# A change to a kernel

A Trainium2 kernel in Tile. Each change is traced through the code before it is run; then its result is given, and at the end why.

## The kernel

This version passes the check below. Lines that stand in the diff are not repeated here, as marked.

~~~python
from collections import deque
from contextlib import ExitStack
import concourse.bass as bass
import concourse.tile as tile
from concourse import mybir
# ... lines 6 to 11 stand in the diff
PSUM = bass.MemoryType.PSUM
P = 128
LN_EPS = 1e-5
EPS = 1e-6
NH = 16
# ... lines 17 to 22 stand in the diff
    ctx: ExitStack,
    tc: tile.TileContext,
    x: bass.AP,
    W_attn: bass.AP,
    b_attn: bass.AP,
    W_proj: bass.AP,
    b_proj: bass.AP,
    score_gain: bass.AP,
    gate_w: bass.AP,
    gate_b: bass.AP,
    w1: bass.AP,
    b1: bass.AP,
    w2: bass.AP,
    b2: bass.AP,
    wg: bass.AP,
    bg: bass.AP,
    w3: bass.AP,
    b3: bass.AP,
    out: bass.AP,
):
    nc = tc.nc
    B, T, C = x.shape
    E, _, F = w1.shape
    NT = B * T
    TB = T // P
    NTB = NT // P
# ... lines 49 to 59 stand in the diff
    ident = const.tile([P, P], F32, name="ident")
    make_identity(nc, ident)
    causal = const.tile([P, CH], F32, name="causal")
    nc.gpsimd.memset(causal, 1.0)
    nc.gpsimd.affine_select(
        out=causal, in_=causal, compare_op=ALU.is_ge, fill=0.0,
        base=0, pattern=[[1, CH]], channel_multiplier=-1,
    )
    hmask = const.tile([P, NH], F32, name="hmask")
    nc.gpsimd.memset(hmask, 1.0)
    for base, step in ((0, -D), (D - 1, D)):
        nc.gpsimd.affine_select(
            out=hmask, in_=hmask, compare_op=ALU.is_ge, fill=0.0,
            base=base, pattern=[[step, NH]], channel_multiplier=1 if step < 0 else -1,
        )
    rmask = const.tile([P, NR], F32, name="rmask")
    nc.vector.tensor_reduce(rmask, hmask.rearrange("p (g r) -> p r g", r=NR), AX.X, ALU.add)
    first = const.tile([P, E], F32, name="first")
    for e in range(E):
# ... lines 79 to 89 stand in the diff
    nc.scalar.dma_start(bp, b_proj.partition_broadcast(P))
    gain = const.tile([P, 1], F32, name="gain")
    nc.scalar.dma_start(gain, score_gain.partition_broadcast(P))
    gb = const.tile([P, E], F32, name="gb")
    nc.scalar.dma_start(gb, gate_b.partition_broadcast(P))
    Wp = const.tile([P, C], F32, name="Wp")
    nc.scalar.dma_start(Wp, W_proj)
    gw = const.tile([P, E], F32, name="gw")
# ... lines 98 to 142 stand in the diff
            for i in range(TB):
                nc.vector.bn_stats(st[:, i, :], xt[:, t0 + i, :])
                nc.vector.bn_aggr(mv[:, i, :], st[:, i, :])
            rstd = ln.tile([P, TB], F32, tag="rstd", name=f"rstd_{b}")
# ... lines 147 to 181 stand in the diff
            nc.vector.tensor_reduce(kmean, ksum, AX.X, ALU.add)
            nc.vector.tensor_scalar_mul(kmean, kmean, 1.0 / T)
            nc.vector.tensor_scalar(kT, kT, kmean, None, ALU.subtract)
            rotate(kR, kT)
            km[b], kmR[b] = [], []
            for to, src, tag in ((km[b], kT, "n"), (kmR[b], kR, "r")):
                for r in range(NR):
                    m = kpool.tile([P, T], F32, tag="km", name=f"km{tag}_{b}_{r}")
                    nc.scalar.activation(m, src, AF.Copy, scale=rmask[:, r : r + 1])
                    to.append(m)
            V[b] = vpool.tile([P, TB, VW], F32, tag="V", name=f"V_{b}")
            nc.gpsimd.memset(V[b], 1.0)
# ... lines 194 to 202 stand in the diff
                    nc.vector.tensor_tensor(
                        V[b][:, c * CB + i, : NH * (D + 1)].rearrange("p (h e) -> p h e", e=D + 1)[:, :, 0:D],
                        pv[:, i * P : (i + 1) * P].rearrange("p (h d) -> p h d", d=D),
                        bv.rearrange("p (h d) -> p h d", d=D),
                        ALU.add,
                    )
        chunks = [(b, c) for b in range(B) for c in range(NC)]
        def pass1():
            n_tiles = 0
            for b, c in chunks:
                a = small.tile([P, CB, NH], F32, tag="asum", name=f"asum_{b}_{c}")
                for i in range(CB):
                    q = slice((c * CB + i) * P, (c * CB + i + 1) * P)
                    for r in range(NR):
                        for g0 in range(2):
                            tiles = [pair(f"s1_{n_tiles + m}") for m in range(2)]
                            for m, g in enumerate((g0, g0 + 2)):
                                for k in range(NC):
                                    w = g if k == 0 else g ^ 1
                                    rows = slice(32 * w, 32 * w + 32)
                                    keys = km[b][r] if k == 0 else kmR[b][r]
                                    nc.tensor.matmul(
                                        tiles[m][:, k, :],
                                        (qT[b] if k == 0 else qR[b])[rows, q],
                                        keys[rows, k * CH : (k + 1) * CH],
                                        start=True, stop=True,
                                    )
                            for m, g in enumerate((g0, g0 + 2)):
                                h = g * NR + r
                                to = a[:, i, h : h + 1]
                                t = tiles[m].rearrange("p k n -> p (k n)")
                                if n_tiles % 3 == 2:
                                    nc.scalar.activation(t, t, AF.Abs, accum_out=to)
                                else:
                                    nc.vector.tensor_reduce(to, t, AX.X, ALU.add, apply_absolute_value=True)
                                n_tiles += 1
                        if (i, r) == (CB - 1, NR - 1):
                            scaled_queries(b, c, a)
                        yield
        scaled = set()
        qS = {}
        def scaled_queries(b, c, a):
            mad = small.tile([P, CB, NH], F32, tag="mad", name=f"mad_{b}_{c}")
            nc.vector.tensor_scalar(mad, a, 1.0 / T, EPS, ALU.mult, ALU.add)
            nc.vector.reciprocal(mad, mad)
            f = small.tile([P, CB, NH, D], F32, tag="f", name=f"f_{b}_{c}", bufs=1)
            nc.vector.tensor_scalar_mul(
                f.rearrange("p i h d -> p (i h) d"),
                mad.rearrange("p i h -> p (i h)").unsqueeze(2).to_broadcast([P, CB * NH, D]),
                gain,
            )
            pf = bank(f"pf_{b}_{c}")
            for i in range(CB):
                nc.tensor.transpose(
                    pf[:, i * P : (i + 1) * P], f[:, i, :, :].rearrange("p h d -> p (h d)"), ident
                )
            qS[b, c] = small.tile([P, CH], F32, tag="qS", name=f"qS_{b}_{c}")
            nc.vector.tensor_tensor(qS[b, c], pf, qT[b][:, c * CH : (c + 1) * CH], ALU.mult)
            scaled.add((b, c))
        later = deque()
        clock = [0]
        def after(steps, fn):
            later.append((clock[0] + steps, fn))
        def tick():
            clock[0] += 1
            for _ in range(len(later)):
                due, fn = later.popleft()
                if due <= clock[0]:
                    fn()
                else:
                    later.append((due, fn))
        def values(b, c, r, jg, us):
            acc = bank(f"av_{b}_{c}_{r}_{jg}")
            for dj in range(CB):
                off = dj * P if jg == c else 0
                for g in range(4):
                    h0 = (g * NR + r) * (D + 1)
                    nc.tensor.matmul(
                        acc[32 * g : 32 * g + 32, off:CH],
                        V[b][:, jg * CB + dj, h0 : h0 + 32],
                        us[dj][g // 2][:, g % 2, : CH - off],
                        start=(dj == 0), stop=(dj == CB - 1),
                    )
            if jg == 0:
                ys[b, c, r] = small.tile([P, CH], F32, tag="ys", name=f"ys_{b}_{c}_{r}")
                nc.scalar.copy(ys[b, c, r], acc)
            else:
                nc.vector.tensor_tensor(ys[b, c, r], acc, ys[b, c, r], ALU.add)
            if jg == c:
                after(1, lambda: normalize(b, c, r))
        def normalize(b, c, r):
            pt = bank(f"py_{b}_{c}_{r}").rearrange("p (i g e) -> p i g e", i=CB, g=4)
            y = ys.pop((b, c, r))
            for i in range(CB):
                nc.tensor.transpose(
                    pt[:, i, :, :].rearrange("p g e -> p (g e)"), y[:, i * P : (i + 1) * P], ident
                )
            rs = small.tile([P, CB, 4], F32, tag="rs", name=f"rs_{b}_{c}_{r}")
            nc.vector.tensor_scalar_add(rs, pt[:, :, :, D], EPS)
            nc.vector.reciprocal(rs, rs)
            if r == 0:
                yt[b, c] = small.tile([P, CB, C], F32, tag="yt", name=f"yt_{b}_{c}")
            nc.vector.tensor_tensor(
                yt[b, c].rearrange("p i (g q d) -> p i g q d", g=4, q=NR)[:, :, :, r, :],
                pt[:, :, :, 0:D],
                rs.unsqueeze(3).to_broadcast([P, CB, 4, D]),
                ALU.mult,
            )
# ... lines 311 to 328 stand in the diff
            for b, c in chunks:
                for r in range(NR):
                    for jg in range(c + 1):
                        us = []
                        for dj in range(CB):
                            j = jg * CB + dj
                            off = dj * P if jg == c else 0
                            w = CH - off
                            yield (b, c), w
                            us.append([])
                            tiles = [pair(f"s2_{n_tiles + m}") for m in range(2)]
                            for g in range(4):
                                rows = slice(32 * g, 32 * g + 32)
                                nc.tensor.matmul(
                                    tiles[g // 2][:, g % 2, off:CH],
                                    km[b][r][rows, j * P : (j + 1) * P],
                                    qS[b, c][rows, off:CH],
                                    start=True, stop=True,
                                )
                            for m in range(2):
                                t = tiles[m][:, :, off:CH]
                                u = upool.tile([P, 2, CH], F32, tag="u", name=f"u_{n_tiles}")
                                uw = u[:, :, :w]
                                if jg == c:
                                    nc.vector.scalar_tensor_tensor(
                                        uw, t, 0.0, causal[:, :w].unsqueeze(1).to_broadcast([P, 2, w]),
                                        ALU.max, ALU.mult,
                                    )
                                else:
                                    nc.scalar.activation(uw, t, AF.Relu)
                                nc.scalar.activation(uw, uw, AF.Square)
                                if not tail[0]:
                                    nc.gpsimd.tensor_tensor(uw, uw, uw, ALU.mult)
                                elif n_tiles % 4:
                                    nc.vector.tensor_tensor(uw, uw, uw, ALU.mult)
                                else:
# ... lines 365 to 383 stand in the diff
                prepare(n // PER_B + 1)
            while w is not None and done + w <= (n - LAG) / N1 * W2 and unit in scaled:
# ... lines 386 to 513 stand in the diff
    "L0_ffn_wg", "L0_ffn_bg", "L0_ffn_w3", "L0_ffn_b3",
]
_OUTS = [((4, 1024, 128), "float32")]
def kernel(**inputs):
    import numpy as _np
    import concourse.bacc as _bacc
    import concourse.tile as _tile
    from concourse import mybir as _mybir
    from concourse.bass_utils import run_bass_kernel_spmd as _run
    nc = _bacc.Bacc("TRN2", target_bir_lowering=False, num_devices=1)
    arrays, args = {}, []
    for name in _INS:
        a = _np.ascontiguousarray(inputs[name])
        arrays[f"in_{name}_dram"] = a
        args.append(nc.dram_tensor(f"in_{name}_dram", a.shape, _mybir.dt.from_np(a.dtype), kind="ExternalInput").ap())
    for i, (shape, dtype) in enumerate(_OUTS):
        dt = _mybir.dt.from_np(_np.dtype(dtype))
        args.append(nc.dram_tensor(f"out_{i}_dram", shape, dt, kind="ExternalOutput").ap())
    with _tile.TileContext(nc) as tc:
        layer_kernel(tc, *args)
    r = _run(nc, [arrays], core_ids=[0])
    got = tuple(r.results[0][f"out_{i}_dram"] for i in range(len(_OUTS)))
    return got[0]
~~~

## The check

Each version is built for the chip and then run in the instruction-level simulator with its race detector on. The run must end, and the outputs must be finite and agree with the reference within bounds. A version can fail by a data race, a semaphore race, a deadlock, NaN or inf, wrong values, a read of memory that it has not written, or a refusal by the build. The simulator fills memory that was never written with NaN and refuses most reads of bytes that still belong to an earlier tile. Tile gives a tile its slot at its first write; tiles of one tag take their slots in the order in which the code first writes them, while other ready work may be reordered; a deadlock over slots is found when the kernel is built.

## Change 1, to the kernel above

~~~diff
--- before.py
+++ after.py
@@ -6,6 +6,8 @@
 from concourse.masks import make_identity
 from concourse._compat import with_exitstack
 F32 = mybir.dt.float32
+I32 = mybir.dt.int32
+U32 = mybir.dt.uint32
 AF = mybir.ActivationFunctionType
 ALU = mybir.AluOpType
 AX = mybir.AxisListType
@@ -17,6 +19,7 @@
 D = 8
 NR = 4
 CH = 512
+TS = 256
 VW = NH * (D + 1) + 24
 @with_exitstack
 def layer_kernel(
@@ -49,11 +52,12 @@
     NC = T // CH
     CB = CH // P
     FB = F // P
+    SB = TS // P
+    N_TILES = (2 * NT + E * (TS - 1)) // TS
     xf = x.flatten_outer_dims().rearrange("(n p) c -> p n c", p=P)
     of = out.flatten_outer_dims().rearrange("(n p) c -> p n c", p=P)
     const = ctx.enter_context(tc.tile_pool(name="const", bufs=1))
     xt = const.tile([P, NTB, C], F32, name="xt")
-    xnT = const.tile([P, NT], F32, name="xnT")
     half = TB // 2
     for i in range(2):
         nc.sync.dma_start(xt[:, i * half : (i + 1) * half, :], xf[:, i * half : (i + 1) * half, :])
@@ -79,11 +83,8 @@
         nc.gpsimd.memset(first[:, e : e + 1], float(E - e))
     Wa = const.tile([P, 3 * C], F32, name="Wa")
     nc.scalar.dma_start(Wa, W_attn)
-    NB = E * FB
-    rows = const.tile([3 * NB + 3, P], F32, name="rows")
-    for i, b in enumerate((b1, b2, bg)):
-        nc.scalar.dma_start(rows[i * NB : (i + 1) * NB, :], b.rearrange("e (f p) -> (e f) p", p=P))
-    nc.scalar.dma_start(rows[3 * NB : 3 * NB + 3, :], b_attn.rearrange("(j p) -> j p", p=P))
+    rows = const.tile([3, P], F32, name="rows")
+    nc.scalar.dma_start(rows, b_attn.rearrange("(j p) -> j p", p=P))
     bv = const.tile([P, C], F32, name="bv")
     nc.scalar.dma_start(bv, b_attn[2 * C : 3 * C].partition_broadcast(P))
     bp = const.tile([P, C], F32, name="bp")
@@ -98,45 +99,50 @@
     nc.scalar.dma_start(gw, gate_w)
     b3s = const.tile([E, C], F32, name="b3s")
     nc.scalar.dma_start(b3s, b3)
+    bes = const.tile([E, 3, F], F32, name="bes")
+    for i, b in enumerate((b1, b2, bg)):
+        nc.scalar.dma_start(bes[:, i, :], b)
     for b in range(1, B):
         nc.sync.dma_start(xt[:, b * TB : (b + 1) * TB, :], xf[:, b * TB : (b + 1) * TB, :])
-    experts = {}
-    wpool = ctx.enter_context(tc.tile_pool(name="wpool", bufs=2))
-    def load_expert(e):
-        w1s = wpool.tile([P, F], F32, tag="w1", name=f"w1_{e}")
-        nc.sync.dma_start(w1s, w1[e])
-        w2s = wpool.tile([P, F], F32, tag="w2", name=f"w2_{e}")
-        nc.sync.dma_start(w2s, w2[e])
-        wgs = wpool.tile([P, FB, F], F32, tag="wg", name=f"wg_{e}")
-        nc.sync.dma_start(wgs, wg[e].rearrange("(k p) g -> p k g", p=P))
-        w3s = wpool.tile([P, FB, C], F32, tag="w3", name=f"w3_{e}")
-        nc.sync.dma_start(w3s, w3[e].rearrange("(k p) h -> p k h", p=P))
-        experts[e] = (w1s, w2s, wgs, w3s)
-    biasT = const.tile([P, 3 * NB + 3], F32, name="biasT")
+    biasT = const.tile([P, 3], F32, name="biasT")
+    ahead = const.tile([P, P], F32, name="ahead")
+    nc.gpsimd.memset(ahead, 1.0)
+    nc.gpsimd.affine_select(
+        out=ahead, in_=ahead, compare_op=ALU.is_gt, fill=0.0,
+        base=0, pattern=[[1, P]], channel_multiplier=-1,
+    )
+    ones = const.tile([P, P], F32, name="ones")
+    nc.gpsimd.memset(ones, 1.0)
+    dram = ctx.enter_context(tc.tile_pool(name="dram", bufs=1, space=bass.MemoryType.DRAM))
+    WX = C + 1
+    xs = dram.tile([N_TILES * TS, WX], F32, name="xs")
+    yd = dram.tile([N_TILES * TS, C], F32, name="yd")
+    xnd = dram.tile([B, P, T], F32, name="xnd")
     with ExitStack() as att:
         pool = lambda name, bufs, **kw: att.enter_context(tc.tile_pool(name=name, bufs=bufs, **kw))
         ln = pool("ln", 1)
         nat = pool("nat", 2)
-        kpool = pool("kpool", 14)
+        kpool = pool("kpool", 12)
         vpool = pool("vpool", 2)
-        upool = pool("upool", 12)
         small = pool("small", 2)
+        gate = pool("gate", 1)
+        wpool = pool("wpool", 2)
+        fp = pool("fp", 2)
         ps = pool("ps", 4, space=PSUM)
         def pair(name):
             return ps.tile([P, 2, CH], F32, tag="pair", name=name)
         def bank(name):
             return pair(name)[:, 0, :]
         pb = bank("pb")
-        nb = 3 * NB + 3
-        nc.tensor.transpose(pb[:, :nb], rows, ident[:nb, :nb])
-        nc.vector.tensor_copy(biasT, pb[:, :nb])
-        bq = biasT[:, 3 * NB : 3 * NB + 1]
-        bk = biasT[:, 3 * NB + 1 : 3 * NB + 2]
+        nc.tensor.transpose(pb[:, :3], rows, ident[:3, :3])
+        nc.vector.tensor_copy(biasT, pb[:, :3])
+        bq, bk = biasT[:, 0:1], biasT[:, 1:2]
         qT, qR, km, kmR, V, yt, ys = {}, {}, {}, {}, {}, {}, {}
         def rotate(dst, src):
             for g in range(4):
                 nc.sync.dma_start(dst[32 * g : 32 * g + 32, :], src[32 * (g ^ 1) : 32 * (g ^ 1) + 32, :])
-        def prepare(b):
+        xnT = {}
+        def normed(b, xn):
             t0 = b * TB
             st = ln.tile([P, TB, 6], F32, tag="st", name=f"st_{b}")
             mv = ln.tile([P, TB, 2], F32, tag="mv", name=f"mv_{b}")
@@ -147,35 +153,41 @@
             nc.vector.tensor_scalar_add(rstd, mv[:, :, 1], LN_EPS)
             nc.scalar.activation(rstd, rstd, AF.Sqrt)
             nc.vector.reciprocal(rstd, rstd)
-            xn = ln.tile([P, TB, C], F32, tag="xn", name=f"xn_{b}")
             for i in range(TB):
                 nc.vector.tensor_scalar(
-                    xn[:, i, :], xt[:, t0 + i, :], mv[:, i, 0:1], rstd[:, i : i + 1],
+                    xn[:, i, 0:C], xt[:, t0 + i, :], mv[:, i, 0:1], rstd[:, i : i + 1],
                     ALU.subtract, ALU.mult,
                 )
             nc.gpsimd.tensor_tensor(
                 xt[:, t0 : t0 + TB, :], xt[:, t0 : t0 + TB, :],
                 bp.unsqueeze(1).to_broadcast([P, TB, C]), ALU.add,
             )
+            xnT[b] = ln.tile([P, T], F32, tag="xnT", name=f"xnT_{b}", bufs=1)
+            for c in range(NC):
+                pt = bank(f"pt_{b}_{c}")
+                for i in range(CB):
+                    nc.tensor.transpose(pt[:, i * P : (i + 1) * P], xn[:, c * CB + i, 0:C], ident)
+                nc.scalar.copy(xnT[b][:, c * CH : (c + 1) * CH], pt)
+            if b:
+                nc.sync.dma_start(xnd[b], xnT[b])
+        def prepare(b):
+            if b:
+                xnT[b] = ln.tile([P, T], F32, tag="xnT", name=f"xnTb_{b}", bufs=1)
+                nc.sync.dma_start(xnT[b], xnd[b])
             qT[b] = nat.tile([P, T], F32, tag="qT", name=f"qT_{b}")
             qR[b] = nat.tile([P, T], F32, tag="qR", name=f"qR_{b}")
             kT = ln.tile([P, T], F32, tag="kT", name=f"kT_{b}")
-            kR = ln.tile([P, TB, C], F32, tag="xn", name=f"kR_{b}").rearrange("p n c -> p (n c)")
+            kR = ln.tile([P, T], F32, tag="kR", name=f"kR_{b}")
             ksum = ln.tile([P, NC], F32, tag="ksum", name=f"ksum_{b}")
             for c in range(NC):
-                pt = bank(f"pxn_{b}_{c}")
-                for i in range(CB):
-                    nc.tensor.transpose(pt[:, i * P : (i + 1) * P], xn[:, c * CB + i, :], ident)
-                at = slice(b * T + c * CH, b * T + (c + 1) * CH)
                 here = slice(c * CH, (c + 1) * CH)
-                nc.scalar.copy(xnT[:, at], pt)
                 pk = bank(f"pk_{b}_{c}")
-                nc.tensor.matmul(pk, Wa[:, C : 2 * C], xnT[:, at], start=True, stop=True)
+                nc.tensor.matmul(pk, Wa[:, C : 2 * C], xnT[b][:, here], start=True, stop=True)
                 nc.scalar.activation(
                     kT[:, here], pk, AF.Identity, bias=bk, accum_out=ksum[:, c : c + 1]
                 )
                 pq = bank(f"pq_{b}_{c}")
-                nc.tensor.matmul(pq, Wa[:, 0:C], xnT[:, at], start=True, stop=True)
+                nc.tensor.matmul(pq, Wa[:, 0:C], xnT[b][:, here], start=True, stop=True)
                 nc.scalar.activation(qT[b][:, here], pq, AF.Identity, bias=bq)
             rotate(qR[b], qT[b])
             kmean = ln.tile([P, 1], F32, tag="kmean", name=f"kmean_{b}")
@@ -194,9 +206,9 @@
             for c in range(NC):
                 pv = bank(f"pv_{b}_{c}")
                 for i in range(CB):
-                    s0 = b * T + (c * CB + i) * P
+                    s0 = (c * CB + i) * P
                     nc.tensor.matmul(
-                        pv[:, i * P : (i + 1) * P], xnT[:, s0 : s0 + P], Wa[:, 2 * C : 3 * C],
+                        pv[:, i * P : (i + 1) * P], xnT[b][:, s0 : s0 + P], Wa[:, 2 * C : 3 * C],
                         start=True, stop=True,
                     )
                 for i in range(CB):
@@ -311,18 +323,23 @@
             if r == NR - 1:
                 after(1, lambda: transpose_y(b, c))
         def transpose_y(b, c):
-            pt = bank(f"pyT_{b}_{c}")
+            pt = pair(f"pyT_{b}_{c}")
             for i in range(CB):
-                nc.tensor.transpose(pt[:, i * P : (i + 1) * P], yt[b, c][:, i, :], ident)
+                nc.tensor.transpose(pt[:, 0, i * P : (i + 1) * P], yt[b, c][:, i, :], ident)
+                nc.tensor.transpose(pt[:E, 1, i * P : (i + 1) * P], we[:, (b * NC + c) * CB + i, :], ident)
             yT = small.tile([P, CH], F32, tag="yT", name=f"yT_{b}_{c}")
-            nc.scalar.copy(yT, pt)
-            after(1, lambda: project(b, c, yT))
-        def project(b, c, yT):
+            nc.scalar.copy(yT, pt[:, 0, :])
+            wT = small.tile([E, CH], F32, tag="wT", name=f"wT_{b}_{c}")
+            nc.vector.tensor_copy(wT, pt[:E, 1, :])
+            after(1, lambda: project(b, c, yT, wT))
+        def project(b, c, yT, wT):
             pp = bank(f"pp_{b}_{c}").rearrange("p (i k) -> p i k", i=CB)
             for i in range(CB):
-                nc.tensor.matmul(pp[:, i, :], yT[:, i * P : (i + 1) * P], Wp, start=True, stop=True)
+                nc.tensor.matmul(pp[:, i, :], yT[:, i * P : (i + 1) * P], Wp, start=True, stop=False)
+                nc.tensor.matmul(pp[:, i, :], wT[:, i * P : (i + 1) * P], b3s, start=False, stop=True)
             t0 = b * TB + c * CB
             nc.vector.tensor_tensor(xt[:, t0 : t0 + CB, :], pp, xt[:, t0 : t0 + CB, :], ALU.add)
+            added(b * NC + c)
         tail = [False]
         def pass2():
             n_tiles = 0
@@ -365,19 +382,239 @@
                                     nc.scalar.activation(uw, uw, AF.Square)
                                 us[-1].append(u)
                                 n_tiles += 1
-                        after(2, lambda b=b, c=c, r=r, jg=jg, us=us: values(b, c, r, jg, us))
+                        after(1, lambda b=b, c=c, r=r, jg=jg, us=us: values(b, c, r, jg, us))
+        grid = [P, NTB, E]
+        over = lambda t: t.unsqueeze(2).to_broadcast(grid)
+        flat = lambda t: t.rearrange("p n e -> p (n e)")
+        we = gate.tile(grid, F32, name="we")
+        slot = [gate.tile([P, NTB], U32, name=f"slot_{k}") for k in range(2)]
+        owner = gate.tile([P, N_TILES], I32, name="owner")
+        biases = gate.tile([P, 3, FB, N_TILES], F32, name="biases")
+        def route(gp, xn):
+            plg = bank("plg")[:, : NTB * E].rearrange("p (n e) -> p n e", e=E)
+            for b in range(B):
+                for i in range(TB):
+                    nc.tensor.matmul(
+                        plg[:, b * TB + i, :], xnT[b][:, i * P : (i + 1) * P], gw, start=True, stop=True
+                    )
+                if b + 1 < B:
+                    normed(b + 1, xn[:, (b + 1) * TB : (b + 2) * TB, :])
+            lg = gp.tile(grid, F32, name="lg")
+            nc.vector.tensor_tensor(lg, plg, gb.unsqueeze(1).to_broadcast(grid), ALU.add)
+            top, hot = [], []
+            for k in range(2):
+                v = gp.tile([P, NTB], F32, name=f"v_{k}")
+                nc.vector.tensor_reduce(v, lg, AX.X, ALU.max)
+                o = gp.tile(grid, F32, name=f"hot_{k}")
+                nc.vector.tensor_tensor(o, lg, over(v), ALU.is_equal)
+                nc.vector.tensor_tensor(o, o, first.unsqueeze(1).to_broadcast(grid), ALU.mult)
+                m = gp.tile([P, NTB], F32, name=f"m_{k}")
+                nc.vector.tensor_reduce(m, o, AX.X, ALU.max)
+                nc.vector.tensor_tensor(o, o, over(m), ALU.is_equal)
+                if k == 0:
+                    nc.vector.scalar_tensor_tensor(flat(lg), flat(o), -3.0e38, flat(lg), ALU.mult, ALU.add)
+                top.append(v)
+                hot.append(o)
+            both = gp.tile(grid, F32, name="both")
+            nc.vector.tensor_tensor(both, hot[0], hot[1], ALU.add)
+            pn = pair("pn")
+            nc.tensor.matmul(pn[:, 0, : NTB * E], ahead, flat(both), start=True, stop=True)
+            nc.tensor.matmul(pn[:, 1, : NTB * E], ones, flat(both), start=True, stop=True)
+            ex = gp.tile([P, NTB], F32, name="ex")
+            nc.vector.tensor_tensor(ex, top[1], top[0], ALU.subtract)
+            nc.scalar.activation(ex, ex, AF.Exp)
+            pr = [gp.tile([P, NTB], F32, name=f"pr_{k}") for k in range(2)]
+            nc.vector.tensor_scalar_add(pr[0], ex, 1.0)
+            nc.vector.reciprocal(pr[0], pr[0])
+            nc.vector.tensor_tensor(pr[1], ex, pr[0], ALU.mult)
+            sums = [gp.tile([P, NTB + 1, E], F32, name=f"sums_{k}") for k in range(2)]
+            nc.vector.memset(sums[0][:, 0:1, :], 0.0)
+            nc.vector.tensor_copy(flat(sums[0][:, 1:, :]), pn[:, 1, : NTB * E])
+            step = 1
+            while step <= NTB:
+                a, o = sums
+                nc.vector.tensor_copy(o[:, :step, :], a[:, :step, :])
+                nc.vector.tensor_tensor(o[:, step:, :], a[:, step:, :], a[:, : NTB + 1 - step, :], ALU.add)
+                sums.reverse()
+                step *= 2
+            before = sums[0]
+            full = NT // TS
+            over_k = gp.tile([P, E, full], F32, name="over_k")
+            nc.vector.tensor_tensor(
+                over_k, before[:, NTB, :].unsqueeze(2).to_broadcast([P, E, full]),
+                steps[:, :full].unsqueeze(1).to_broadcast([P, E, full]), ALU.is_gt,
+            )
+            ends = [gp.tile([P, E], F32, name=f"ends_{k}") for k in range(2)]
+            own = gp.tile([P, E], F32, name="own")
+            nc.vector.tensor_reduce(own, over_k, AX.X, ALU.add)
+            nc.vector.tensor_copy(ends[0], own)
+            step = 1
+            while step < E:
+                a, o = ends
+                nc.vector.tensor_copy(o[:, :step], a[:, :step])
+                nc.vector.tensor_tensor(o[:, step:], a[:, step:], a[:, : E - step], ALU.add)
+                ends.reverse()
+                step *= 2
+            end = ends[0]
+            start = ends[1]
+            nc.vector.tensor_tensor(start, end, own, ALU.subtract)
+            nc.vector.tensor_scalar_mul(start, start, float(TS))
+            at = gp.tile(grid, F32, name="at")
+            nc.vector.tensor_tensor(flat(at), pn[:, 0, : NTB * E], flat(before[:, :NTB, :]), ALU.add)
+            nc.vector.tensor_tensor(at, at, start.unsqueeze(1).to_broadcast(grid), ALU.add)
+            for k in range(2):
+                o = gp.tile(grid, F32, name=f"at_{k}")
+                nc.vector.tensor_tensor(o, at, hot[k], ALU.mult)
+                f = gp.tile([P, NTB], F32, name=f"slotf_{k}")
+                nc.vector.tensor_reduce(f, o, AX.X, ALU.add)
+                nc.vector.tensor_copy(slot[k], f)
+            past = gp.tile([P, N_TILES, E], F32, name="past")
+            nc.vector.tensor_tensor(
+                past, tiles_f.unsqueeze(2).to_broadcast([P, N_TILES, E]),
+                end.unsqueeze(1).to_broadcast([P, N_TILES, E]), ALU.is_ge,
+            )
+            of_tile = gp.tile([P, N_TILES], F32, name="of_tile")
+            nc.vector.tensor_reduce(of_tile, past, AX.X, ALU.add)
+            nc.vector.tensor_scalar_min(of_tile, of_tile, float(E - 1))
+            nc.vector.tensor_copy(owner, of_tile)
+            one = gp.tile([E, N_TILES], F32, name="one")
+            nc.vector.tensor_scalar(one, of_tile[:E, :], expert_f[:E, :], None, ALU.is_equal)
+            pbs = bank("pbs")[:, : 3 * FB * N_TILES].rearrange("p (i f n) -> p i f n", i=3, f=FB)
+            for i in range(3):
+                for f in range(FB):
+                    nc.tensor.matmul(pbs[:, i, f, :], bes[:, i, f * P : (f + 1) * P], one, start=True, stop=True)
+            nc.vector.tensor_copy(
+                biases.rearrange("p i f n -> p (i f n)"), pbs.rearrange("p i f n -> p (i f n)")
+            )
+            for k in range(2):
+                nc.vector.tensor_copy(xn[:, :, C], pr[k])
+                for n in range(NTB):
+                    nc.gpsimd.indirect_dma_start(
+                        out=xs, out_offset=bass.IndirectOffsetOnAxis(ap=slot[k][:, n : n + 1], axis=0),
+                        in_=xn[:, n, :], in_offset=None,
+                    )
+            nc.vector.tensor_tensor(hot[0], hot[0], over(pr[0]), ALU.mult)
+            nc.vector.tensor_tensor(hot[1], hot[1], over(pr[1]), ALU.mult)
+            nc.vector.tensor_tensor(we, hot[0], hot[1], ALU.add)
+        loaded, zs, ss = {}, {}, {}
+        def load(i):
+            e = nc.sync.value_load(owner[0:1, i : i + 1], min_val=0, max_val=E - 1)
+            this = bass.DynSlice(e, 1)
+            xg = fp.tile([P, SB, WX], F32, tag="xg", name=f"xg_{i}")
+            nc.sync.dma_start(xg, xs[i * TS : (i + 1) * TS, :].rearrange("(n p) c -> p n c", p=P))
+            w1s = wpool.tile([P, F], F32, tag="w1", name=f"w1_{i}")
+            nc.sync.dma_start(w1s, w1[this, :, :].rearrange("e p f -> p (e f)"))
+            w2s = wpool.tile([P, F], F32, tag="w2", name=f"w2_{i}")
+            nc.sync.dma_start(w2s, w2[this, :, :].rearrange("e p f -> p (e f)"))
+            wgs = wpool.tile([P, FB, F], F32, tag="wg", name=f"wg_{i}")
+            nc.sync.dma_start(wgs, wg[this, :, :].rearrange("e (k p) g -> p (e k) g", p=P))
+            w3s = wpool.tile([P, FB, C], F32, tag="w3", name=f"w3_{i}")
+            nc.sync.dma_start(w3s, w3[this, :, :].rearrange("e (k p) h -> p (e k) h", p=P))
+            loaded[i] = (xg, w1s, w2s, wgs, w3s)
+        def up(i):
+            xg, w1s, w2s, _, _ = loaded[i]
+            pt = bank(f"px_{i}")
+            for n in range(SB):
+                nc.tensor.transpose(pt[:, n * P : (n + 1) * P], xg[:, n, 0:C], ident)
+            xT = fp.tile([P, TS], F32, tag="xT", name=f"xT_{i}")
+            nc.scalar.copy(xT, pt[:, :TS])
+            hs = pair(f"h_{i}").rearrange("p k (f n) -> p k f n", f=FB)
+            for f in range(FB):
+                for k, w in enumerate((w1s, w2s)):
+                    nc.tensor.matmul(hs[:, k, f, :], w[:, f * P : (f + 1) * P], xT, start=True, stop=True)
+            z = fp.tile([P, FB, TS], F32, tag="z", name=f"z_{i}")
+            for f in range(FB):
+                nc.scalar.activation(z[:, f, :], hs[:, 0, f, :], AF.Identity, bias=biases[:, 0, f, i : i + 1])
+                nc.vector.scalar_tensor_tensor(
+                    z[:, f, :], hs[:, 1, f, :], biases[:, 1, f, i : i + 1], z[:, f, :], ALU.add, ALU.mult
+                )
+            zs[i] = z
+        def mix(i):
+            wgs = loaded[i][3]
+            z = zs.pop(i)
+            s = fp.tile([P, FB, TS], F32, tag="s", name=f"s_{i}")
+            pg = bank(f"g_{i}").rearrange("p (g n) -> p g n", g=FB)
+            for g in range(FB):
+                for f in range(FB):
+                    nc.tensor.matmul(
+                        pg[:, g, :], wgs[:, f, g * P : (g + 1) * P], z[:, f, :],
+                        start=(f == 0), stop=(f == FB - 1),
+                    )
+                nc.scalar.activation(s[:, g, :], pg[:, g, :], AF.Silu, bias=biases[:, 2, g, i : i + 1])
+            ss[i] = s
+        def down(i):
+            xg, _, _, _, w3s = loaded.pop(i)
+            s = ss.pop(i)
+            py = bank(f"y_{i}").rearrange("p (n c) -> p n c", c=C)[:, :SB, :]
+            for n in range(SB):
+                for g in range(FB):
+                    nc.tensor.matmul(
+                        py[:, n, :], s[:, g, n * P : (n + 1) * P], w3s[:, g, :],
+                        start=(g == 0), stop=(g == FB - 1),
+                    )
+            y = fp.tile([P, SB, C], F32, tag="y", name=f"ye_{i}")
+            nc.vector.tensor_tensor(y, py, xg[:, :, C:WX].to_broadcast([P, SB, C]), ALU.mult)
+            nc.sync.dma_start(yd[i * TS : (i + 1) * TS, :].rearrange("(n p) c -> p n c", p=P), y)
+        def expert_steps():
+            for i in range(N_TILES + 3):
+                if i < N_TILES:
+                    load(i)
+                if 1 <= i <= N_TILES:
+                    up(i - 1)
+                if 2 <= i <= N_TILES + 1:
+                    mix(i - 2)
+                if i >= 3:
+                    down(i - 3)
+                yield
+        times = {}
+        def added(t):
+            times[t] = times.get(t, 0) + 1
+            if times[t] == 2:
+                nc.sync.dma_start(of[:, t * CB : (t + 1) * CB, :], xt[:, t * CB : (t + 1) * CB, :])
+        def collect(t):
+            for k in range(2):
+                got = fp.tile([P, CB, C], F32, tag="got", name=f"got_{t}_{k}")
+                for i in range(CB):
+                    n = t * CB + i
+                    nc.gpsimd.indirect_dma_start(
+                        out=got[:, i, :], out_offset=None, in_=yd,
+                        in_offset=bass.IndirectOffsetOnAxis(ap=slot[k][:, n : n + 1], axis=0),
+                    )
+                nc.vector.tensor_tensor(xt[:, t * CB : (t + 1) * CB, :], got, xt[:, t * CB : (t + 1) * CB, :], ALU.add)
+            added(t)
         N1 = len(chunks) * CB * NR
         PER_B = N1 // B
         W2 = B * NR * sum(
             CH - (dj * P if jg == c else 0) for c in range(NC) for jg in range(c + 1) for dj in range(CB)
         )
         LAG = PER_B * 5 // 8
-        prepare(0)
-        for e in range(2):
-            load_expert(e)
-        one, two = pass1(), pass2()
+        FIRST, LAST = PER_B // 4, N1 - PER_B * 3 // 8
+        with ExitStack() as routing:
+            gp = routing.enter_context(tc.tile_pool(name="route", bufs=1, side="right"))
+            xn = gp.tile([P, NTB, WX], F32, name="xn")
+            zero = gp.tile([P, N_TILES * TS * WX // P // 6], F32, name="zero")
+            nc.gpsimd.memset(zero, 0.0)
+            zn = N_TILES * TS * WX // P // 6
+            for i in range(6):
+                nc.sync.dma_start(
+                    xs.rearrange("(p n) c -> p (n c)", p=P)[:, i * zn : (i + 1) * zn], zero
+                )
+            steps = gp.tile([P, NT // TS], F32, name="steps")
+            tiles_f = gp.tile([P, N_TILES], F32, name="tiles_f")
+            expert_f = gp.tile([P, 1], F32, name="expert_f")
+            for t, pattern, cm in (
+                (steps, [[TS, NT // TS]], 0), (tiles_f, [[1, N_TILES]], 0), (expert_f, [[0, 1]], 1)
+            ):
+                nc.gpsimd.iota(
+                    t, pattern=pattern, base=0, channel_multiplier=cm, allow_small_or_imprecise_dtypes=True
+                )
+            normed(0, xn[:, :TB, :])
+            prepare(0)
+            route(gp, xn)
+        upool = att.enter_context(tc.tile_pool(name="upool", bufs=10, side="right"))
+        one, two, three = pass1(), pass2(), expert_steps()
         unit, w = next(two)
-        done = 0
+        done = tiles_done = chunks_done = 0
         for n in range(N1):
             next(one)
             if n % PER_B == LAG + 4 and n // PER_B + 1 < B:
@@ -386,128 +623,21 @@
                 done += w
                 unit, w = next(two, (None, None))
                 tick()
+            while tiles_done < N_TILES + 3 and tiles_done <= (n - FIRST) / (LAST - FIRST) * (N_TILES + 3):
+                next(three)
+                tiles_done += 1
+            if tiles_done == N_TILES + 3 and chunks_done < NT // CH and n % 4 == 3:
+                collect(chunks_done)
+                chunks_done += 1
         tail[0] = True
         while w is not None:
             unit, w = next(two, (None, None))
             tick()
+            if chunks_done < NT // CH:
+                collect(chunks_done)
+                chunks_done += 1
         while later:
             tick()
-    with ExitStack() as ffn:
-        pool = lambda name, bufs, **kw: ffn.enter_context(tc.tile_pool(name=name, bufs=bufs, **kw))
-        gp = pool("gp", 1)
-        hp = pool("hp", 3)
-        ps_h = pool("ps_h", 6, space=PSUM)
-        ps_y = pool("ps_y", 2, space=PSUM)
-        plg = ps_y.tile([P, CB, P], F32, tag="y", name="plg")
-        plg = plg.rearrange("p i k -> p (i k)")[:, : NTB * E].rearrange("p (n e) -> p n e", e=E)
-        for n in range(NTB):
-            nc.tensor.matmul(plg[:, n, :], xnT[:, n * P : (n + 1) * P], gw, start=True, stop=True)
-        grid = [P, NTB, E]
-        over = lambda t: t.unsqueeze(2).to_broadcast(grid)
-        flat = lambda t: t.rearrange("p n e -> p (n e)")
-        lg = gp.tile(grid, F32, name="lg")
-        nc.vector.tensor_tensor(lg, plg, gb.unsqueeze(1).to_broadcast(grid), ALU.add)
-        top, hot = [], []
-        for r in range(2):
-            v = gp.tile([P, NTB], F32, name=f"v_{r}")
-            nc.vector.tensor_reduce(v, lg, AX.X, ALU.max)
-            o = gp.tile(grid, F32, name=f"hot_{r}")
-            nc.vector.tensor_tensor(o, lg, over(v), ALU.is_equal)
-            nc.vector.tensor_tensor(o, o, first.unsqueeze(1).to_broadcast(grid), ALU.mult)
-            m = gp.tile([P, NTB], F32, name=f"m_{r}")
-            nc.vector.tensor_reduce(m, o, AX.X, ALU.max)
-            nc.vector.tensor_tensor(o, o, over(m), ALU.is_equal)
-            if r == 0:
-                nc.vector.scalar_tensor_tensor(flat(lg), flat(o), -3.0e38, flat(lg), ALU.mult, ALU.add)
-            top.append(v)
-            hot.append(o)
-        ex = gp.tile([P, NTB], F32, name="ex")
-        nc.vector.tensor_tensor(ex, top[1], top[0], ALU.subtract)
-        nc.scalar.activation(ex, ex, AF.Exp)
-        p1 = gp.tile([P, NTB], F32, name="p1")
-        nc.vector.tensor_scalar_add(p1, ex, 1.0)
-        nc.vector.reciprocal(p1, p1)
-        nc.vector.tensor_tensor(ex, ex, p1, ALU.mult)
-        we = gp.tile(grid, F32, name="we")
-        nc.vector.tensor_tensor(hot[0], hot[0], over(p1), ALU.mult)
-        nc.vector.tensor_tensor(hot[1], hot[1], over(ex), ALU.mult)
-        nc.vector.tensor_tensor(we, hot[0], hot[1], ALU.add)
-        zs, ss, accs = {}, {}, {}
-        def bank(name):
-            return ps_h.tile([P, CH], F32, tag="h", name=name)
-        def begin(t):
-            pw = bank(f"pw_{t}")
-            for i in range(CB):
-                nc.tensor.transpose(pw[:E, i * P : (i + 1) * P], we[:, t * CB + i, :], ident)
-            wT = hp.tile([E, CH], F32, tag="wT", name=f"wT_{t}")
-            nc.vector.tensor_copy(wT, pw[:E, :])
-            pb3 = ps_y.tile([P, CB, C], F32, tag="y", name=f"pb3_{t}")
-            for i in range(CB):
-                nc.tensor.matmul(pb3[:, i, :], wT[:, i * P : (i + 1) * P], b3s, start=True, stop=True)
-            accs[t] = xt[:, t * CB : (t + 1) * CB, :]
-            nc.vector.tensor_tensor(accs[t], pb3, accs[t], ALU.add)
-        def up(t, e):
-            w1s, w2s, _, _ = experts[e]
-            rhs = xnT[:, t * CH : (t + 1) * CH]
-            z = hp.tile([P, FB, CH], F32, tag="z", name=f"z_{t}_{e}")
-            for f in range(FB):
-                p1 = bank(f"h1_{t}_{e}_{f}")
-                nc.tensor.matmul(p1, w1s[:, f * P : (f + 1) * P], rhs, start=True, stop=True)
-                p2 = bank(f"h2_{t}_{e}_{f}")
-                nc.tensor.matmul(p2, w2s[:, f * P : (f + 1) * P], rhs, start=True, stop=True)
-                at = e * FB + f
-                nc.scalar.activation(z[:, f, :], p1, AF.Identity, bias=biasT[:, at : at + 1])
-                nc.vector.scalar_tensor_tensor(
-                    z[:, f, :], p2, biasT[:, NB + at : NB + at + 1], z[:, f, :], ALU.add, ALU.mult
-                )
-            zs[t, e] = z
-        def mix(t, e):
-            _, _, wgs, _ = experts[e]
-            z = zs.pop((t, e))
-            s = hp.tile([P, FB, CH], F32, tag="s", name=f"s_{t}_{e}")
-            for g in range(FB):
-                pg = bank(f"g_{t}_{e}_{g}")
-                for f in range(FB):
-                    nc.tensor.matmul(
-                        pg, wgs[:, f, g * P : (g + 1) * P], z[:, f, :], start=(f == 0), stop=(f == FB - 1)
-                    )
-                at = 2 * NB + e * FB + g
-                nc.scalar.activation(s[:, g, :], pg, AF.Silu, bias=biasT[:, at : at + 1])
-            ss[t, e] = s
-        def down(t, e):
-            _, _, _, w3s = experts[e]
-            s = ss.pop((t, e))
-            py = ps_y.tile([P, CB, C], F32, tag="y", name=f"y_{t}_{e}")
-            for i in range(CB):
-                for g in range(FB):
-                    nc.tensor.matmul(
-                        py[:, i, :], s[:, g, i * P : (i + 1) * P], w3s[:, g, :],
-                        start=(g == 0), stop=(g == FB - 1),
-                    )
-            acc = accs[t]
-            for i in range(CB):
-                nc.vector.scalar_tensor_tensor(
-                    acc[:, i, :], py[:, i, :], we[:, t * CB + i, e : e + 1], acc[:, i, :], ALU.mult, ALU.add
-                )
-            if e == E - 1:
-                nc.sync.dma_start(of[:, t * CB : (t + 1) * CB, :], acc)
-        items = [(t, e) for e in range(E) for t in range(NT // CH)]
-        for n in range(len(items) + 2):
-            if n < len(items):
-                up(*items[n])
-            if 1 <= n <= len(items):
-                mix(*items[n - 1])
-            if n >= 2:
-                t, e = items[n - 2]
-                if t == NT // CH - 1 and e + 2 < E:
-                    load_next = e + 2
-                else:
-                    load_next = None
-                if e == 0:
-                    begin(t)
-                down(t, e)
-                if load_next is not None:
-                    load_expert(load_next)
 _INS = [
     "L0_attn_x", "L0_attn_W_attn", "L0_attn_b_attn", "L0_attn_W_proj", "L0_attn_b_proj", "L0_attn_score_gain",
     "L0_ffn_gate_w", "L0_ffn_gate_b", "L0_ffn_w1", "L0_ffn_b1", "L0_ffn_w2", "L0_ffn_b2",
~~~

### Trace

1. The hunks in order:
   - Imports and constants: adds I32, U32 and `TS = 256`.
   - Setup: adds `SB` and `N_TILES`; drops the global `xnT`; `rows` and `biasT` shrink to 3; adds `bes`, `ahead`, `ones`.
   - DRAM tiles `xs`, `yd`, `xnd`.
   - Pools: `kpool` 14 to 12. `gate`, `wpool` (2) and `fp` (2) now sit beside attention. `upool` goes from 12 to 10, on the right side.
   - `normed`/`prepare` split: `xnT` becomes a one-slot tag, with a round trip through `xnd`.
   - `transpose_y` and `project` gain `wT` and `b3s`. `after` goes from 2 to 1.
   - New: `route`, `load`, `up`, `mix`, `down`, `expert_steps`, `added`, `collect`.
   - The driver loop interleaves three streams. The old dense ffn block is removed.

2. Shapes. NT=4096, NTB=32, TB=8. `.rearrange("p k (f n) -> p k f n", f=FB)` must give n=TS, so FB=2 and F=256. E is not printed; 8 is taken. N_TILES = (8192+2040)//256 = 39. `zero` has 39·2·129/6 = 1677 columns exactly, so six stores cover all of `xs`. `pbs` uses 234 columns and `plg` uses 256, both inside one bank.

3. Does the memory fit? Bytes per partition:
   - const 27392, ln 12640, nat 16384, kpool 49152, vpool 10752, small 23680
   - gate 2400, wpool 10240, fp 18496

   These sum to 171136. With `upool` at 40960 the total is 212096, against about 208 KiB, so about 700 bytes remain. The route pool takes about 36096 and is closed before `upool` opens. This fits with E=8.

4. Routing arithmetic. `ahead[k, m]` is 1 for m > k, so the matmul gives an exclusive prefix over partitions. `sums` has 33 rows with row 0 zero. Steps 1 to 32 give an inclusive scan, so `before[n]` counts the earlier blocks. `over_k` compares the count with 0, 256, ..., 3840, which is the ceiling of count/256, at most 16. `ends` scans 1, 2, 4, and `start` overwrites only the stale buffer. Slots are unique and below 39·256. `slot` is computed before `hot` is scaled. This closes.

5. Is `xs` or `yd` read unwritten? `xs` is zeroed first and the scatters follow through the same tile. Empty slots have zero weight in column C, so `y` is a finite value times 0. `down` writes all rows of `yd`. `collect` starts only at `tiles_done == N_TILES + 3`, reached at n=116. Three chunks are collected at n=119, 123 and 127, and the rest in the tail loop. Each chunk gets two `added` calls before its store.

6. `project`: for each i, a `start=True` matmul is followed at once by `start=False, stop=True` on the same columns. The Trainium skill's PSUM page says a first matmul clears the bits of the whole bank but not the data. Earlier columns are finished by then, so nothing is lost.

7. `kpool` with 12 slots: does batch 1 starve? `prepare(1)` runs at n=24 and needs 8 tiles with 4 free. The other four can take those of `kmR[0]`, whose last reads are pass-1 steps 28 to 31, before batch 1 starts at n=32. That holds if any freed slot may be used. With strict rotation the passing code itself would stall at n=34, where `kmR[1][2]` would need `km[0][0]`, which pass 2 still reads at n=35. Closed.

8. `xnT` with one slot: `prepare(0)` and the batch-0 logits read it before `normed(1)` is coded, and the later batches follow the same order. `plg` holds one PSUM slot while the `pt` tiles cycle through the other three. No cycle here.

9. Slots of the expert pipeline. `load` writes `xg`, tag "xg", in `fp = pool("fp", 2)`. The tile is read last in `down`: `nc.vector.tensor_tensor(y, py, xg[:, :, C:WX]...)`. Unrolling `expert_steps`:
   - trip 0: load(0)
   - trip 1: load(1), up(0)
   - trip 2: load(2), up(1), mix(0)
   - trip 3: load(3), up(2), mix(1), down(0)

   load(2) is the third `xg` tile with two slots. `xg_0` is held until down(0) in trip 3. Likewise `w3_2` waits for `w3_0`, which down(0) reads last. Can the scheduler simply run down(0) early?

10. down(0) needs `py = bank("y_0")`, and every `bank` is a tile of the one tag "pair" in `ps` with 4 slots. Tiles of one tag are first written in code order. In trip 3 that order is px_2, h_2, g_1, y_0. px_2's first write is `nc.tensor.transpose(pt..., xg[:, n, 0:C], ident)` with `xg_2`. The chain is:
    - px_2 waits for the DMA into xg_2;
    - xg_2 waits for the release of xg_0;
    - the release of xg_0 waits for down(0)'s multiply, which reads y_0;
    - y_0 may be first written only after px_2.

    The chain closes on itself. Four PSUM slots do not help, because the hold is the order of first writes and not a shortage of banks.

11. Could something loosen it? `tag="xg"` carries no `bufs` override and `wpool` also has 2. The loads depend on nothing else that could free xg_0. `loaded.pop(i)` is only Python bookkeeping and frees no slot. The interleaving of passes 1 and 2 between trips adds more "pair" tiles but never moves y_0 ahead of px_2. The cycle does not depend on E or on the data. A lifetime spanning trips i to i+3 needs more than two slots when up(i+2) is coded before down(i).

12. Left open: whether `w1[this, :, :].rearrange("e p f -> p (e f)")` with a size-1 `e` is accepted. The printed lines do not show it, and the Trainium skill does not say. The space sum has little slack but closes. The certain fault on every schedule is the cycle among xg_2, xg_0, y_0 and px_2. The forecast is that the build reports a deadlock over slots.

Verdict before the run: it deadlocks (chance of passing: 6 in 100).

### Result

The version deadlocked.

~~~text
DeadlockException: Deadlock detected!
Tile V_2_3795 (needed by I-3796, InstMemset from kernel.py::205) is waiting for a slot of tag 'V' of pool 'vpool' (bufs=2); all of that tag's slots are held by V_0_262, V_1_1524.
Tile xnTb_2_3748 (needed by I-3749, InstDMACopy from kernel.py::176) is waiting for a slot of tag 'xnT' of pool 'ln' (bufs=1); all of that tag's slots are held by xnTb_1_1477.
Tile xg_2_1046 (needed by I-1047, InstDMACopy from kernel.py::504) is waiting for a slot of tag 'xg' of pool 'fp' (bufs=2); all of that tag's slots are held by xg_0_897, xg_1_964.
Tile w3_2_1054 (needed by I-1055, InstDMACopy from kernel.py::512) is waiting for a slot of tag 'w3' of pool 'wpool' (bufs=2); all of that tag's slots are held by w3_0_905, w3_1_972.
If the tiles on a line above must be live at the same time, raise bufs= for their tag or give some of them another tag.
  line 662, in kernel: with _tile.TileContext(nc) as tc:
~~~

## Trying a fix

Steps 9 and 10 found it: `xg_2` and `w3_2` each wait for two held slots (bufs=2), `down(0)` being coded after `up(2)`. `V_2` and `xnTb_2` are likely stalled behind that. `down` must precede `up`; a third `xg` slot exceeds the bytes left in step 3.

~~~diff
--- before.py
+++ after.py
@@ -558,4 +558,6 @@
         def expert_steps():
             for i in range(N_TILES + 3):
+                if i >= 3:
+                    down(i - 3)
                 if i < N_TILES:
                     load(i)
@@ -564,6 +566,4 @@
                 if 2 <= i <= N_TILES + 1:
                     mix(i - 2)
-                if i >= 3:
-                    down(i - 3)
                 yield
         times = {}
~~~

In trip 3 `y_0` now comes before `px_2`. It needs only `s_0`, `w3_0` and `xg_0`, all reachable from trip 2, so its multiply frees `xg_0` and its matmuls free `w3_0`. Tags `z` and `s` still fit two slots, and the space total is unchanged. A hidden fault may remain in the register-indexed weight loads, the indirect DMAs or the slots of batches 2 and 3, which the stalled build never reached. Chance of passing: 76 in 100.

The patched version passed the check.

The run confirms that the new trip order breaks the cycle; it was not run on a chip. The patch cures the fault and keeps three streams and all slot counts, but `xg_2` still cannot be filled until `down(0)` in trip 3. "`down` must precede `up`" is too strict: here it holds for two slots, with both stages taking their PSUM tiles from the one tag "pair". A third slot for both `xg` and `w3` would also remove the wait, but it takes 1056 + 1024 = 2080 bytes per partition, so another pool would have to shrink; that was not run. "never reached" is false for the weight loads and for the scatters into `xs`: `xg_0`, `xg_1`, `w3_0` and `w3_1` held slots, so their first writes were ordered, and the loads of `xg` read `xs` after the scatters.

## Why change 1 failed

Tiles of one tag are first written in code order, the rule stated with the check, so a stage that frees a slot must not take its "pair" tile behind a stage that needs that slot. Before the change the experts ran after attention, `load_expert(e + 2)` was coded after the last `down` of expert e, and "h" and "y" were separate PSUM tags.

On a chip. The build stops while the instructions are being ordered, so no program exists and nothing reaches a chip.

The trace in hindsight. The forecast of a deadlock over slots was right. Steps 9 to 11 decided it, and the message names `xg_2` and `w3_2` with the predicted holders.

Step 5 is false in two counts. "reached at n=116": with FIRST=8, LAST=116 and 42 trips, the last trip needs 41 <= (n-8)/108*42, met at n=114. "Three chunks are collected at n=119, 123 and 127": four are, at 115, 119, 123 and 127.

E=8 in steps 2 to 4 was assumed, and step 7 assumed that any freed slot may be used. The patched version keeps those pools and slot counts and passed, so neither stood in its way. It also settles the doubt of step 12: the `w1[this, :, :]` lines are accepted.

To carry over. When a software pipeline over tiles is added, count the trips from each tile's load to its last reader against `bufs`, and check whether that last reader must first write a shared PSUM tag behind a stage that waits for the newer load.
